# A change to a kernel

A Trainium2 kernel in Tile for eight cores. Each change is traced through the code before it is run; then its result is given, and at the end why.

## The inputs

From the reference program:

~~~python
kernel_name = 'mk_adaln_ffn_d2_seqx_r8_2c241c'
~~~

The reference program's inputs, by name, type and shape, before any split over the cores:

~~~text
x: bfloat16 [32, 128, 128]
cond_1024: bfloat16 [32, 128]
L0_ffn_W_gate: bfloat16 [128, 8]
L0_ffn_W1: bfloat16 [8, 128, 512]
L0_ffn_b1: bfloat16 [8, 512]
L0_ffn_W2: bfloat16 [8, 512, 128]
L0_ffn_b2: bfloat16 [8, 128]
L1_cond_w_W: bfloat16 [256, 256]
L1_cond_w_b: bfloat16 [256]
L1_cond_wx_W: bfloat16 [128, 128]
L1_cond_wx_b: bfloat16 [128]
L1_cond_wh_W: bfloat16 [128, 128]
L1_cond_wh_b: bfloat16 [128]
L1_ffn_router_w: bfloat16 [8, 128]
L1_ffn_w_fc: bfloat16 [8, 512, 128]
L1_ffn_w_proj: bfloat16 [8, 128, 512]
L1_ffn_shared_fc: bfloat16 [512, 128]
L1_ffn_shared_proj: bfloat16 [128, 512]
~~~

## The kernel

This version passes the check below.

~~~python
import bisect
import concourse.bass as bass
from concourse import mybir
AF = mybir.ActivationFunctionType
ALU = mybir.AluOpType
AX = mybir.AxisListType
f32 = mybir.dt.float32
bf16 = mybir.dt.bfloat16
f16 = mybir.dt.float16
ET = mybir.EngineType
S = 128
NB = 4
E8 = 8
L0T = [8, 8, 16, 32, 32, 32]
L1T = [32, 32, 32, 16, 8, 8]
STEP = 1189.0
LAT = 260.0
def input_shard_spec():
    return {
        "x": (("core_a", "core_b", "hbm"), None, None),
        "cond_1024": (("core_a", "core_b", "hbm"), None),
    }
class Op:
    __slots__ = ("eng", "dur", "fn", "deps", "start", "fin")
    def __init__(self, eng, dur, fn, deps=()):
        self.eng, self.dur, self.fn, self.deps = eng, dur, fn, [d for d in deps if d is not None]
        self.start = self.fin = None
class Timeline:
    def __init__(self):
        self.iv = []
    def fit(self, t, dur):
        i = bisect.bisect_left(self.iv, (t, t))
        if i > 0 and self.iv[i - 1][1] > t:
            t = self.iv[i - 1][1]
        while i < len(self.iv) and self.iv[i][0] < t + dur:
            t = max(t, self.iv[i][1])
            i += 1
        return t
    def add(self, a, b):
        bisect.insort(self.iv, (a, b))
class Sched:
    def __init__(self):
        self.tl = {e: Timeline() for e in ("pe", "act", "dve", "pool", "sp")}
        self.ops = []
        self.banks = {}
    def put(self, op, t):
        for d in op.deps:
            t = max(t, d.fin + (LAT if d.eng != op.eng else (130.0 if op.eng not in ("pe", "act") else 0.0)))
        t = self.tl[op.eng].fit(t, op.dur)
        op.start, op.fin = t, t + op.dur
        self.tl[op.eng].add(op.start, op.fin)
        self.ops.append(op)
        return op
    def fixed(self, op, t):
        op.start, op.fin = t, t + op.dur
        self.tl[op.eng].add(op.start, op.fin)
        self.ops.append(op)
        return op
    def late(self, op, t):
        op.start, op.fin = t, t + op.dur
        self.ops.append(op)
        return op
    def reserve(self, eng, a, b):
        self.tl[eng].add(a, b)
    def job(self, names, ops, t):
        best = None
        for nm in names:
            bk = self.banks.setdefault(nm, [])
            t0 = t
            gaps = [(-1e18, bk[0][0])] if bk else [(-1e18, 1e18)]
            for i in range(len(bk)):
                gaps.append((bk[i][1], bk[i + 1][0] if i + 1 < len(bk) else 1e18))
            for g0, g1 in gaps:
                tt = max(t0, g0 + LAT)
                if tt >= g1:
                    continue
                sim = {}
                cur = {}
                ok = True
                for op in ops:
                    s = tt
                    for d in op.deps:
                        f = sim[id(d)] if id(d) in sim else d.fin
                        s = max(s, f + (LAT if d.eng != op.eng else (130.0 if op.eng not in ("pe", "act") else 0.0)))
                    s = max(s, cur.get(op.eng, 0))
                    s = self.tl[op.eng].fit(s, op.dur)
                    sim[id(op)] = s + op.dur
                    cur[op.eng] = s + op.dur
                    if s + op.dur + LAT > g1:
                        ok = False
                        break
                if ok:
                    if best is None or s + op.dur < best[0]:
                        best = (s + op.dur, nm, tt)
                    break
        _, nm, tt = best
        prev = {}
        for op in ops:
            if op.eng in prev:
                op.deps.append(prev[op.eng])
            prev[op.eng] = op
            self.put(op, tt)
        bisect.insort(self.banks[nm], (min(o.start for o in ops), max(o.fin for o in ops)))
        return nm
def kernel(tc, ins, outs):
    nc = tc.nc
    out = outs[0]
    import contextlib
    with contextlib.ExitStack() as st:
        cp = st.enter_context(tc.sbuf_pool(name="c", bufs=1))
        pp = st.enter_context(tc.psum_pool(name="ps", bufs=1))
        def sb(name, shape, dt):
            return cp.tile(shape, dt, name=name)
        pe, act, dve, pool, sp = nc.tensor, nc.scalar, nc.vector, nc.gpsimd, nc.sync
        xo = sb("xo", [128, 4, 128], bf16)
        cb = sb("cb", [128, 4, 128], bf16)
        c4 = sb("c4", [4, 128], bf16)
        Wg = sb("Wg", [128, 8], bf16)
        b1 = sb("b1", [8, 512], bf16)
        b2 = sb("b2", [8, 128], bf16)
        W1 = sb("W1", [128, 8, 512], bf16)
        W2 = sb("W2", [128, 8, 512], bf16)
        Wx = sb("Wx", [128, 256], bf16)
        Wr = sb("Wr", [128, 256], bf16)
        wx = sb("wx", [128, 128], bf16)
        wh = sb("wh", [128, 128], bf16)
        bia = sb("bia", [1, 512], bf16)
        FCn = sb("FCn", [128, 9, 512], bf16)
        PJn = sb("PJn", [128, 9, 512], bf16)
        rw = sb("rw", [8, 128], bf16)
        If = sb("If", [128, 128], f32)
        Ib = sb("Ib", [128, 128], bf16)
        Ih = sb("Ih", [128, 128], f16)
        I8 = sb("I8", [128, 128], bf16)
        onesh = sb("onesh", [128, 512], f16)
        Dm = sb("Dm", [8, 8, 512], f16)
        dum = sb("dum", [128, 2], f32)
        D0a = sb("D0a", [128, 4, 2], f32)
        Zt = sb("Zt", [128, 4], f32)
        Hc = sb("Hc", [128, 4], f32)
        D0b = sb("D0b", [128, 4, 6], f32)
        D1b = sb("D1b", [128, 4, 6], f32)
        def bank(name):
            return pp.tile([128, 512], f32, name=name)
        ph, po, pc = bank("ph"), bank("po"), bank("pc")
        BK = {n: bank(n) for n in ("b0", "b1k", "b2k", "ya", "oa")}
        KW = dict(start=False, stop=True, skip_group_check=True)
        K1 = dict(start=True, stop=True, skip_group_check=True)
        prod = sb("prod", [128, 4, 128], f32)
        lg = sb("lg", [128, 4], f32)
        lga = sb("lga", [128, 8, 4], f32)
        cap = ins["cond_1024"][:, :]
        xT = sb("xT", [128, 128, 4], bf16)
        gx = sb("gx", [128, 4, 8], f32)
        r8 = sb("r8", [128, 4, 8], f32)
        rd = sb("rd", [128, 4, 8], f32)
        rT = sb("rT", [128, 8], bf16)
        nrT = sb("nrT", [128, 8], bf16)
        nWr = sb("nWr", [128, 256], bf16)
        nwh = sb("nwh", [128, 128], bf16)
        HS = sb("HS", [128, 129, 4, 6], f16)
        BIG = sb("BIG", [128, 4], f32)
        nH0 = sb("nH0", [128, 4], f32)
        sc = 1.0 / float(128.0 ** 0.5)
        ENG = {ET.PE, ET.Activation, ET.DVE, ET.Pool, ET.SP}
        st.enter_context(tc.manual_schedule(engines=ENG))
        if True:
            sp.dma_start(out=xo[:], in_=ins["x"][:, :, :].rearrange("b t d -> t b d"))
            act.dma_start(out=cb[:], in_=bass.AP(cap.tensor, cap.offset, [[0, 128], [128, 4], [1, 128]]))
            act.dma_start(out=Wg[:], in_=ins["L0_ffn_W_gate"][:, :])
            act.dma_start(out=c4[:], in_=cap)
            dve.memset(dum[:], 0.0)
            act.activation(dum[:, 0:1], dum[:, 1:2], AF.Exp)
            def ldW1(h):
                es = slice(4 * h, 4 * h + 4)
                sp.dma_start(out=W1[:, es, :], in_=ins["L0_ffn_W1"][es, :, :].rearrange("e d h -> d e h"))
            sp.dma_start(out=Wr[:], in_=ins["L1_cond_w_W"][128:256, :])
            ldW1(0)
            sp.dma_start(out=b1[:], in_=ins["L0_ffn_b1"][:, :])
            sp.dma_start(out=b2[:], in_=ins["L0_ffn_b2"][:, :])
            pool.memset(If[:], 0.0)
            pool.affine_select(out=If[:], in_=If[:], compare_op=ALU.not_equal, fill=1.0, base=0,
                               pattern=[[-1, 128]], channel_multiplier=1)
            dve.memset(onesh[:], 1.0)
            dve.memset(D0a[:], 0.0)
            dve.memset(D0b[:], 0.0)
            dve.memset(D1b[:], 0.0)
            dve.memset(D0b[:, :, 2], -1.0)
            dve.memset(D0b[:, :, 3], 1.0)
            dve.tensor_copy(Ib[:], If[:])
            pool.tensor_copy(Ih[:], If[:])
            pool.dma_start(out=bia[:, 0:256], in_=ins["L1_cond_w_b"][:].unsqueeze(0))
            pool.dma_start(out=bia[:, 256:384], in_=ins["L1_cond_wx_b"][:].unsqueeze(0))
            pool.dma_start(out=bia[:, 384:512], in_=ins["L1_cond_wh_b"][:].unsqueeze(0))
            dve.tensor_scalar(I8[:], If[:], 8.0, None, ALU.mult)
            for b in range(4):
                dve.scalar_tensor_tensor(prod[:, b, :], xo[:, b, :], sc, cb[:, b, :], ALU.mult, ALU.mult, accum_out=lg[:, b:b + 1])
            for b in range(4):
                pe.matmul(BK["b0"][:, 128 * b:128 * b + 128], xo[:, b, :], Ib[:], start=(b == 0), stop=True, skip_group_check=True)
            act.copy(xT[:].rearrange("p t b -> p b t"), BK["b0"][:].rearrange("p (b t) -> p b t", b=4))
            for b in range(4):
                pe.matmul(BK["b1k"][:, 8 * b:8 * b + 8], xT[:, :, b], Wg[:], start=(b == 0), stop=True, skip_group_check=True)
            pe.matmul(BK["b2k"][:, 128:132], c4[:], Ib[0:4, 0:4], **K1)
            for i in range(3):
                pe.matmul(BK["oa"][:], onesh[:, 0:128], onesh[:], **K1)
            pe.matmul(ph[:], bia[:, 0:128], onesh[0:1, :], **K1)
            pe.matmul(po[:], bia[:, 128:256], onesh[0:1, :], **K1)
            pe.matmul(pc[:, 0::2], bia[:, 384:512], onesh[0:1, 0:256], **K1)
            pe.matmul(pc[:, 1::2], bia[:, 256:384], onesh[0:1, 0:256], **KW)
            for i in range(3):
                pe.matmul(BK["oa"][:], onesh[:, 0:128], onesh[:], **K1)
        with tc.collective(replica_groups=[list(range(8))], shared_outs=[lga[:]], sems=1) as cc:
            (recv,) = cc.sems
            inc = cc.remote_dma_broadcast_einops(lga[:], lg[:], remote_sem=recv, repeat="R p f -> S p R f")
            pool.memset(W1[0:1, 4, 0:1], 0.0)
            pool.memset(W2[0:1, 0, 0:1], 0.0)
            pool.memset(W2[0:1, 4, 0:1], 0.0)
            ldW1(1)
            for h in range(2):
                es = slice(4 * h, 4 * h + 4)
                sp.dma_start(out=W2[:, es, :].rearrange("p e (k d) -> p e k d", k=4),
                             in_=ins["L0_ffn_W2"][es, :, :].rearrange("e (p k) d -> p e k d", k=4))
            sp.dma_start(out=wh[:], in_=ins["L1_cond_wh_W"][:, :])
            sp.dma_start(out=Wx[:], in_=ins["L1_cond_w_W"][0:128, :])
            sp.dma_start(out=wx[:], in_=ins["L1_cond_wx_W"][:, :])
            sp.dma_start(out=rw[:], in_=ins["L1_ffn_router_w"][:, :])
            sp.dma_start(out=FCn[:, 0:8, :].rearrange("p e (k d) -> p e k d", k=4),
                         in_=ins["L1_ffn_w_fc"][:, :, :].rearrange("e (p k) d -> p e k d", k=4))
            sp.dma_start(out=FCn[:, 8, :].rearrange("p (k d) -> p k d", k=4),
                         in_=ins["L1_ffn_shared_fc"][:, :].rearrange("(p k) d -> p k d", k=4))
            sp.dma_start(out=PJn[:, 0:8, :], in_=ins["L1_ffn_w_proj"][:, :, :].rearrange("e d h -> d e h"))
            sp.dma_start(out=PJn[:, 8, :], in_=ins["L1_ffn_shared_proj"][:, :])
            cc.wait_inc(recv, 16, acquire=[lga[:]])
        nmx = sb("nmx", [128, 1], f32)
        ea = sb("ea", [128, 32], f32)
        eo = sb("eo", [128, 4], f32)
        Z = sb("Z", [128, 1], f32)
        rZ = sb("rZ", [128, 1], f32)
        w = sb("w", [128, 4], f32)
        g = sb("g", [128, 4, 8], f32)
        gd = sb("gd", [128, 4, 8], f32)
        ge = sb("ge", [128, 4, 8], f32)
        gu = sb("gu", [128, 4, 8], f32)
        gs = sb("gs", [128, 4], f32)
        gr = sb("gr", [128, 4], f32)
        gw = sb("gw", [128, 4, 8], f32)
        rd2 = sb("rd2", [128, 4, 8], f32)
        m = sb("m", [128, 4, 8], f16)
        wm = sb("wm", [128, 4, 8], f16)
        mT = sb("mT", [8, 128, 4], f16)
        if True:
            dve.tensor_copy(gx[:], BK["b1k"][:, 0:32].rearrange("p (b e) -> p b e", e=8))
            for b in range(4):
                dve.max(r8[:, b, :], gx[:, b, :])
            dve.tensor_tensor(rd[:], gx[:], r8[:, :, 0:1].to_broadcast([128, 4, 8]), ALU.subtract)
            dve.tensor_tensor(rd2[:], gx[:], r8[:, :, 1:2].to_broadcast([128, 4, 8]), ALU.subtract)
            dve.tensor_reduce(nmx[:], lga[:].rearrange("p r b -> p (r b)"), AX.X, ALU.max, negate=True)
            dve.tensor_copy(Hc[:], BK["b2k"][:, 128:132])
            dve.tensor_scalar(nH0[:], Hc[:], -1.0, None, ALU.mult)
            dve.tensor_copy(HS[:, 0, :, 3], Hc[:])
            dve.tensor_tensor(BIG[:], nH0[:], Hc[:], ALU.max)
            dve.tensor_tensor(HS[:, 0, :, 5], HS[:, 0, :, 3], Hc[:], ALU.subtract)
            dve.tensor_scalar(D1b[:, :, 2], BIG[:], 1.0, 49152.0, ALU.max, ALU.mult)
            dve.tensor_scalar(D1b[:, :, 3], D1b[:, :, 2], -1.0, None, ALU.mult)
            act.activation(eo[:], lg[:], AF.Exp, bias=nmx[:])
            act.activation(ea[:], lga[:].rearrange("p r b -> p (r b)"), AF.Exp, bias=nmx[:], accum_out=Z[:])
            dve.tensor_tensor(gd[:], rd[:], eo[:].unsqueeze(2).to_broadcast([128, 4, 8]), ALU.mult)
            dve.reciprocal(rZ[:], Z[:])
            dve.tensor_scalar(w[:], eo[:], rZ[:], None, ALU.mult)
            act.activation(ge[:], gd[:], AF.Exp, scale=rZ[:])
            act.activation(dum[:, 0:1], dum[:, 1:2], AF.Sigmoid)
            for b in range(4):
                dve.scalar_tensor_tensor(gu[:, b, :], rd2[:, b, :], 0.0, ge[:, b, :], ALU.is_ge, ALU.mult, accum_out=gs[:, b:b + 1])
            dve.reciprocal(gr[:], gs[:])
            dve.tensor_tensor(gw[:], gu[:], w[:].unsqueeze(2).to_broadcast([128, 4, 8]), ALU.mult)
            dve.tensor_tensor(m[:], gu[:], gr[:].unsqueeze(2).to_broadcast([128, 4, 8]), ALU.mult)
            dve.tensor_tensor(wm[:], gw[:], gr[:].unsqueeze(2).to_broadcast([128, 4, 8]), ALU.mult)
            T0 = L0T[0]
            for b in range(4):
                pe.matmul(BK["ya"][0:8, T0 * b:T0 * b + T0], m[:, b, :], Ih[:, 0:T0], start=(b == 0), stop=True, skip_group_check=True)
            act.copy(mT[:, 0:T0, :].rearrange("p t b -> p b t"), BK["ya"][0:8, 0:4 * T0].rearrange("p (b t) -> p b t", b=4))
            def fD0():
                dve.tensor_tensor(Dm[:, :, 0:4 * T0], mT[:, 0:T0, :].rearrange("p t b -> p (t b)").unsqueeze(1).to_broadcast([8, 8, 4 * T0]),
                                  If[0:8, 0:8].unsqueeze(2).to_broadcast([8, 8, 4 * T0]), ALU.mult)
            act.mul(nWr[:], Wr[:], -1.0)
            act.mul(nwh[:], wh[:], -1.0)
        sc_ = Sched()
        x1h = sb("x1h", [128, 128, 4], bf16)
        x1l = sb("x1l", [128, 128, 4], bf16)
        GEN = ["b0", "b1k", "b2k"]
        NM0, NM1 = 4 * max(L0T), 4 * max(L1T)
        SET0 = [(sb(f"MV_{i}", [128, 8 * NM0], f16), sb(f"H0_{i}", [128, 32 * NM0], f16)) for i in range(2)]
        SET1 = [(sb(f"HB_{i}", [128, NM1], f16), sb(f"H2_{i}", [128, 36 * NM1], bf16), sb(f"YM_{i}", [128, 8, 128], bf16)) for i in range(2)]
        def mmd(ncol):
            return max(28.0, 2.0 + 0.84 * ncol)
        def l0_chunk(t0, T, tmin, prev=None, par=0):
            if prev is not None:
                tmin = max(tmin, prev.fin + LAT)
            n = 4 * T
            ne = min(4, 512 // n)
            G = min(32, 512 // n)
            tok = slice(t0, t0 + T)
            MV = SET0[par][0][:, 0:8 * n].rearrange("p (e n) -> p e n", n=n)
            H = SET0[par][1][:, 0:32 * n].rearrange("p (i n) -> p i n", n=n)
            vt = xT[:, tok, :].rearrange("p t b -> p (t b)")
            evM = {}
            dmo = []
            qn = min(n, 32)
            for q0 in range(4 * t0, 4 * t0 + n if t0 else 0, qn):
                def fD(q0=q0):
                    pool.tensor_tensor(Dm[:, :, q0:q0 + qn], mT[:].rearrange("p t b -> p (t b)")[:, q0:q0 + qn].unsqueeze(1).to_broadcast([8, 8, qn]),
                                       If[0:8, 0:8].unsqueeze(2).to_broadcast([8, 8, qn]), ALU.mult)
                dmo.append(sc_.put(Op("pool", 580.0, fD, [mto[t0]]), tmin))
            for e0 in range(0, 8, ne):
                if t0 == 0 and e0:
                    dmo.append(sc_.put(Op("dve", 335.0, fD0, [evM[0]]), tmin))
                hold = {}
                ops = []
                for e in range(e0, e0 + ne):
                    def fA(e=e, e0=e0, hold=hold):
                        seg = BK[hold["b"]][:, (e - e0) * n:(e - e0 + 1) * n].rearrange("p (t b) -> p t b", b=4)
                        for b in range(4):
                            pe.matmul(seg[:, :, b], wm[:, b, e:e + 1].to_broadcast([128, 128]), Ih[:, tok], start=(e == e0 and b == 0), stop=True, skip_group_check=True)
                    ops.append(Op("pe", 4 * mmd(T), fA))
                npe = len(ops)
                step_e = min(ne, max(1, 256 // n))
                for e in range(e0, e0 + ne, step_e):
                    def fB(e=e, e0=e0, hold=hold, step_e=step_e):
                        dve.tensor_tensor(MV[:, e:e + step_e, :], BK[hold["b"]][:, (e - e0) * n:(e - e0 + step_e) * n].rearrange("p (e n) -> p e n", n=n),
                                          vt.unsqueeze(1).to_broadcast([128, step_e, n]), ALU.mult)
                    o = Op("dve", 70 + 1.04 * step_e * n, fB, [ops[npe - 1]])
                    ops.append(o)
                    for j in range(step_e):
                        evM[e + j] = o
                hold["b"] = sc_.job(GEN, ops, tmin)
            ev = {}
            gE = G // 4
            for i0 in range(0, 32, G):
                hold = {}
                e0 = i0 // 4
                def fA(e0=e0, hold=hold):
                    bk = BK[hold["b"]]
                    for k in range(4):
                        for e in range(gE):
                            j = k * gE + e
                            pe.matmul(bk[:, j * n:(j + 1) * n], W1[:, e0 + e, k::4], MV[:, e0 + e, :], start=(t0 == 0 and j == 0), stop=True, skip_group_check=True)
                def fA2(e0=e0, hold=hold):
                    bk = BK[hold["b"]]
                    for k in range(4):
                        pe.matmul(bk[:, k * gE * n:(k + 1) * gE * n].rearrange("p (e n) -> p e n", n=n), b1[:, k::4], Dm[:, e0:e0 + gE, 4 * t0:4 * t0 + n], start=(t0 > 0 and k == 0), stop=True, skip_group_check=True)
                Hf = H[:, i0:i0 + G, :].rearrange("p i n -> p (i n)")
                def fB(Hf=Hf, hold=hold):
                    act.activation(Hf[:, 0:256], BK[hold["b"]][:, 0:256], AF.Relu)
                def fB2(Hf=Hf, hold=hold):
                    act.activation(Hf[:, 256:512], BK[hold["b"]][:, 256:512], AF.Relu)
                a = Op("pe", max(440.0, G * mmd(n)), fA, [evM[e0 + e] for e in range(gE)])
                a2 = Op("pe", 440.0, fA2, dmo)
                aa = [a2, a] if t0 else [a, a2]
                aa[1].deps.append(aa[0])
                b = Op("act", 275.0, fB, [aa[1]])
                b_ = Op("act", 275.0, fB2, [aa[1]])
                hold["b"] = sc_.job(GEN, aa + [b, b_], tmin)
                for i in range(i0, i0 + G):
                    ev[i] = b_
            ops = []
            def fI():
                y = BK["ya"]
                pe.matmul(y[:, 0:n], b2[:], mT[:, tok, :].rearrange("p t b -> p (t b)"), **K1)
                for b in range(4):
                    pe.matmul(y[:, 0:n].rearrange("p (t b) -> p t b", b=4)[:, :, b], xo[:, b, :], I8[:, tok], **KW)
            ops.append(Op("pe", mmd(n) + 4 * mmd(T), fI))
            for i0 in range(0, 32, min(G, 8)):
                def fY(i0=i0):
                    for i in range(i0, i0 + min(G, 8)):
                        j = i % G
                        k, e = j // gE, i // G * gE + j % gE
                        pe.matmul(BK["ya"][:, 0:n], W2[:, e, 128 * k:128 * k + 128], H[:, i, :], **KW)
                ops.append(Op("pe", min(G, 8) * mmd(n), fY, [ev[i0], ops[0]]))
            def fh():
                act.mul(x1h[:, tok, :].rearrange("p t b -> p (t b)"), BK["ya"][:, 0:n], 0.125)
            def fl():
                dve.scalar_tensor_tensor(x1l[:, tok, :].rearrange("p t b -> p (t b)"), BK["ya"][:, 0:n], 0.125,
                                         x1h[:, tok, :].rearrange("p t b -> p (t b)"), ALU.mult, ALU.subtract)
            oh = Op("act", 60 + 0.84 * n, fh, ops[1:])
            ol = Op("dve", 70 + 1.05 * n, fl, [oh])
            ops += [oh, ol]
            sc_.job(["ya"], ops, tmin)
            xh = x1h[:, tok, :].rearrange("p t b -> p (t b)")
            xl = x1l[:, tok, :].rearrange("p t b -> p (t b)")
            last = None
            a0 = t0
            while a0 < t0 + T:
                a1 = min(t0 + T, (a0 // 64 + 1) * 64)
                r0, k = a0 % 64, a1 - a0
                nn = 4 * k
                G0 = ph[:, 4 * a0:4 * a0 + nn]
                G1 = po[:, 4 * a0:4 * a0 + nn]
                C = pc[:, 8 * r0:8 * r0 + 2 * nn]
                xh = x1h[:, a0:a1, :].rearrange("p t b -> p (t b)")
                xl = x1l[:, a0:a1, :].rearrange("p t b -> p (t b)")
                deps = [oh]
                if a0 >= 64:
                    def fz(r0=r0, nn=nn, C=C):
                        dve.memset(C, 0.0)
                    z_ = sc_.put(Op("dve", 65 + 1.05 * nn, fz, [hdone[a1 - 65]]), hdone[a1 - 65].fin + LAT)
                    deps.append(z_)
                W3 = ((G0, 0, Wx[:, 0:128]), (G1, 128, Wx[:, 128:256]), (C[:, 1::2], 256, wx[:]))
                def fP(a0=a0, nn=nn, W3=W3, C=C, xh=xh):
                    one = onesh[0:1, 0:nn]
                    for d, w0, w in W3:
                        if a0 >= 64 and w0 == 256:
                            pe.matmul(d, bia[:, w0:w0 + 128], one, **KW)
                        pe.matmul(d, w, xh, **KW)
                    if a0 >= 64:
                        pe.matmul(C[:, 0::2], bia[:, 384:512], one, **KW)
                def fP2(W3=W3, xl=xl):
                    for d, w0, w in W3:
                        pe.matmul(d, w, xl, **KW)
                p1 = sc_.put(Op("pe", (5 if a0 >= 64 else 3) * mmd(nn), fP, deps), tmin)
                p_ = sc_.put(Op("pe", 3 * mmd(nn), fP2, [p1, ol]), tmin)
                if last is None or p_.fin > last.fin:
                    last = p_
                a0 = a1
            return last
        dm1 = sb("dm1", [1, 1], f32)
        def step(t, B):
            hi, nlo = HS[:, t, :, 3], HS[:, t, :, 5]
            r = t % 64
            hid = ph[:, 4 * t:4 * t + 4]
            og = po[:, 4 * t:4 * t + 4]
            cx = pc[:, 8 * r:8 * r + 8]
            cxv = cx.rearrange("p (b two) -> p b two", two=2)
            c = cxv[:, :, 0]
            def f_pe():
                pe.matmul(og, Wr[:, 128:256], hi, **KW)
                pe.matmul(og, nWr[:, 128:256], nlo, **KW)
                pe.matmul(hid, Wr[:, 0:128], hi, **KW)
                pe.matmul(hid, nWr[:, 0:128], nlo, **KW)
                pe.matmul(c, wh[:], hi, **KW)
                pe.matmul(c, nwh[:], nlo, **KW)
            sc_.late(Op("pe", 180.0, f_pe), B)
            sc_.reserve("pe", B - 10, B + 185)
            def f_sig():
                act.activation(Zt[:], og, AF.Sigmoid, scale=-1.0)
                act.activation(D0a[:, :, 1], hid, AF.Sigmoid)
            sc_.late(Op("act", 110.0, f_sig), B + 227)
            def f_th():
                act.activation(D1b[:].rearrange("p b s -> p s b")[:, 0::4, :], cxv[:, :, 1].unsqueeze(1).to_broadcast([128, 2, 4]), AF.Tanh)
            sc_.late(Op("act", 58.0, f_th), B + 709)
            sc_.reserve("act", B + 210, B + 350)
            sc_.reserve("act", B + 690, B + 770)
            def f_z():
                dve.tensor_scalar(D0b[:].rearrange("p b s -> p s b")[:, 1::4, :], Zt[:].unsqueeze(1).to_broadcast([128, 2, 4]), 1e-30, -1.0, ALU.max, ALU.mult)
                dve.tensor_tensor_scan(cx, D0a[:].rearrange("p a b -> p (a b)"), cx, 0.0, ALU.mult, ALU.add)
                dve.scalar_tensor_tensor(D1b[:].rearrange("p b s -> p s b")[:, 1::4, :], Zt[:].unsqueeze(1).to_broadcast([128, 2, 4]), 1.0, Hc[:].unsqueeze(1).to_broadcast([128, 2, 4]), ALU.subtract, ALU.mult)
                dve.reciprocal(D0b[:, :, 4], D0b[:, :, 1])
                dve.tensor_copy(dm1[0:1, 0:1], D0b[0:1, 3, 4:5])
            sc_.late(Op("dve", 310.0, f_z), B + 433)
            def f_u():
                dve.tensor_tensor_scan(HS[:, t + 1, :, :].rearrange("p b s -> p (b s)"), D0b[:].rearrange("p b s -> p (b s)"),
                                       D1b[:].rearrange("p b s -> p (b s)"), 0.0, ALU.mult, ALU.add)
            sc_.late(Op("dve", 100.0, f_u), B + 940)
            sc_.reserve("dve", B + 420, B + 1045)
            def f_h():
                pool.tensor_tensor(Hc[:], HS[:, t + 1, :, 3], HS[:, t + 1, :, 5], ALU.subtract)
            sc_.reserve("pool", B + 1180, B + 1360)
            sc_.late(Op("pool", 150.0, f_h), B + 1195)
        def hfin(t, B):
            o = Op("dve", 100.0, None)
            o.start, o.fin = B + 940, B + 1040
            return o
        def fmT():
            for b in range(4):
                pe.matmul(BK["oa"][0:8, 128 * b:128 * b + 128], m[:, b, :], Ih[:], start=(b == 0), stop=True, skip_group_check=True)
        mtp = Op("pe", 440.0, fmT)
        mto = {}
        jm = [mtp]
        for i in range(1, len(L0T)):
            ts = slice(sum(L0T[:i]), sum(L0T[:i + 1]))
            def fmTe(ts=ts):
                act.copy(mT[:, ts, :].rearrange("p t b -> p b t"), BK["oa"][0:8, :].rearrange("p (b t) -> p b t", b=4)[:, :, ts])
            mto[ts.start] = Op("act", 60 + 3.4 * L0T[i], fmTe, [mtp])
            jm.append(mto[ts.start])
        Tn = [(sum(L0T[:i]), L0T[i]) for i in range(len(L0T))]
        cur = 0.0
        rdy = l0_chunk(Tn[0][0], Tn[0][1], 0.0)
        sc_.job(["oa"], jm, rdy.fin)
        l0f = [rdy]
        hdone = {}
        for i, (t0, T) in enumerate(Tn):
            start = max(cur, rdy.fin + 200)
            for s in range(T):
                step(t0 + s, start + s * STEP)
                hdone[t0 + s] = hfin(t0 + s, start + s * STEP)
            cur = start + T * STEP
            if i + 1 < len(Tn):
                l0f.append(l0_chunk(Tn[i + 1][0], Tn[i + 1][1], max(0.0, l0f[0].fin - 300.0), l0f[i - 1] if i >= 1 else None, (i + 1) % 2))
                rdy = l0f[-1]
                print("chunk", i, start, "next ready", rdy.fin, "end", cur)
        FCT = sb("FCT", [128, 9, 512], bf16)
        PJT = sb("PJT", [128, 9, 512], bf16)
        tr = {}
        for nm, src, dst in (("f", FCn, FCT), ("p", PJn, PJT)):
            for e in (8, 0, 1, 2, 3, 4, 5, 6, 7):
                hold = {}
                def fA(nm=nm, src=src, e=e, hold=hold):
                    bk = BK[hold["b"]]
                    for k in range(4):
                        i_ = src[:, e, 128 * k:128 * k + 128] if nm == "f" else src[:, e, k::4]
                        pe.matmul(bk[:, 128 * k:128 * k + 128], i_, Ib[:], start=(k == 0), stop=True, skip_group_check=True)
                ops = [Op("pe", 450.0, fA)]
                for h in range(2):
                    def fB(dst=dst, e=e, hold=hold, h=h):
                        act.copy(dst[:, e, 256 * h:256 * h + 256], BK[hold["b"]][:, 256 * h:256 * h + 256])
                    ops.append(Op("act", 275.0, fB, [ops[0]]))
                hold["b"] = sc_.job(GEN, ops, 10000.0)
                tr[(nm, e)] = ops[-1]
        NC1 = len(L1T)
        hold_r = {}
        def fRa():
            pe.matmul(BK[hold_r["b"]][:, 0:8], rw[:], Ib[0:8, 0:8], **K1)
        def fRb():
            act.copy(rT[:], BK[hold_r["b"]][:, 0:8])
            act.mul(nrT[:], BK[hold_r["b"]][:, 0:8], -1.0)
        ra = Op("pe", 30.0, fRa)
        rb = Op("act", 120.0, fRb, [ra])
        hold_r["b"] = sc_.job(GEN, [ra, rb], 8000.0)
        OUT = [sb(f"OUT{i}", [128, 128], bf16) for i in range(NC1)]
        EV = [sb(f"EV{i}", [128, 8, 128], bf16) for i in range(NC1)]
        ov = out[:, :, :].rearrange("(r b) t d -> r t b d", b=4)
        def l1_chunk(ci, t0, T, prev, cc):
            n = 4 * T
            G = min(36, 512 // n)
            hd = hdone[t0 + T - 1]
            tmin = hd.fin
            if prev is not None:
                tmin = max(tmin, prev.fin + LAT)
            tk = slice(t0 + 1, t0 + T + 1)
            lt = sb(f"lt{ci}", [n, 8], f32)
            l8 = sb(f"l8{ci}", [n, 8], f32)
            nb = sb(f"nb{ci}", [n, 1], f32)
            sg = sb(f"sg{ci}", [n, 8], f32)
            mm_ = sb(f"mm{ci}", [n, 8], f32)
            par = ci % 2
            HB = SET1[par][0][:, 0:n]
            YM = SET1[par][2][0:n]
            H2 = SET1[par][1][:, 0:36 * n].rearrange("p (i n) -> p i n", n=n)
            hold = {}
            def fA(hold=hold):
                bk = BK[hold["b"]]
                pe.matmul(bk[0:n, 0:8], HS[:, tk, :, 3], rT[:], **K1)
                pe.matmul(bk[0:n, 0:8], HS[:, tk, :, 5], nrT[:], **KW)
            a = Op("pe", 120.0, fA, [hd])
            def fB(hold=hold):
                dve.tensor_copy(lt[:], BK[hold["b"]][0:n, 0:8])
                dve.max(l8[:], lt[:])
                dve.scalar_tensor_tensor(nb[:], l8[:, 0:1], -1.0, l8[:, 1:2], ALU.mult, ALU.subtract)
            b = Op("dve", 450.0, fB, [a])
            hold["b"] = sc_.job(GEN, [a, b], tmin)
            def fpk():
                dve.tensor_tensor(HB.rearrange("p (t b) -> p t b", b=4), HS[:, tk, :, 3], HS[:, tk, :, 5], ALU.subtract)
            o0 = sc_.put(Op("dve", 70 + 1.05 * n, fpk, [hd]), tmin)
            def fC():
                act.activation(sg[:], lt[:], AF.Sigmoid, bias=nb[:], scale=2.0)
            c = sc_.put(Op("act", 100.0, fC, [b]), tmin)
            def fD():
                dve.scalar_tensor_tensor(mm_[:], lt[:], l8[:, 1:2], sg[:], ALU.is_ge, ALU.mult)
            d = sc_.put(Op("dve", 80.0, fD, [c]), tmin)
            tiles = [(8, k) for k in range(4)] + [(e, k) for e in range(8) for k in range(4)]
            ev = {}
            for i0 in range(0, 36, G):
                grp = tiles[i0:i0 + G]
                hold = {}
                ng = len(grp) * n
                def fA(grp=grp, hold=hold):
                    bk = BK[hold["b"]]
                    for j, (e, k) in enumerate(grp):
                        pe.matmul(bk[:, j * n:(j + 1) * n], FCT[:, e, 128 * k:128 * k + 128], HB, start=(j == 0), stop=True, skip_group_check=True)
                a = Op("pe", min(840.0, len(grp) * mmd(n)), fA, [o0] + [tr[("f", e)] for e, k in grp])
                def fC(i0=i0, grp=grp):
                    h = H2[:, i0:i0 + len(grp), :].rearrange("p e n -> p (e n)")
                    dve.tensor_tensor(h, h, h, ALU.mult)
                jb = [a]
                for c0 in range(0, ng, 256):
                    c1 = min(ng, c0 + 256)
                    def fB(i0=i0, c0=c0, c1=c1, grp=grp, hold=hold):
                        act.activation(H2[:, i0:i0 + len(grp), :].rearrange("p e n -> p (e n)")[:, c0:c1], BK[hold["b"]][:, c0:c1], AF.Relu)
                    jb.append(Op("act", 62 + 0.83 * (c1 - c0), fB, [a]))
                b = jb[-1]
                hold["b"] = sc_.job(GEN, jb, tmin)
                c = sc_.put(Op("dve", 55 + 0.53 * ng, fC, [b]), tmin)
                for j in range(len(grp)):
                    ev[i0 + j] = c
            def fI():
                o = BK["oa"]
                pe.matmul(o[0:n, 0:128], x1h[:, t0:t0 + T, :].rearrange("p t b -> p (t b)"), Ib[:], **K1)
                pe.matmul(o[0:n, 0:128], x1l[:, t0:t0 + T, :].rearrange("p t b -> p (t b)"), Ib[:], **KW)
            def fS():
                for i in range(4):
                    pe.matmul(BK["oa"][0:n, 0:128], H2[:, i, :], PJT[:, 8, 128 * i:128 * i + 128], **KW)
            ops = [Op("pe", 2 * mmd(128), fI)]
            ops.append(Op("pe", 4 * mmd(128), fS, [ops[0], ev[3], tr[("p", 8)]]))
            if n > 32:
                for e0 in range(0, 8, 4):
                    hold = {}
                    jb = []
                    for e in range(e0, e0 + 4):
                        def fO(e=e, e0=e0, hold=hold):
                            for k in range(4):
                                pe.matmul(BK[hold["b"]][0:n, 128 * (e - e0):128 * (e - e0) + 128], H2[:, 4 + 4 * e + k, :], PJT[:, e, 128 * k:128 * k + 128],
                                          start=(e == e0 and k == 0), stop=True, skip_group_check=True)
                        jb.append(Op("pe", 4 * mmd(128), fO, [ev[4 + 4 * e + k] for k in range(4)] + [tr[("p", e)]]))
                    for e in range(e0, e0 + 4, 2):
                        def fY(e=e, e0=e0, hold=hold):
                            dve.tensor_tensor(YM[:, e:e + 2, :], BK[hold["b"]][0:n, 128 * (e - e0):128 * (e - e0) + 256].rearrange("p (e d) -> p e d", d=128),
                                              mm_[:, e:e + 2].unsqueeze(2).to_broadcast([n, 2, 128]), ALU.mult)
                        jb.append(Op("dve", 330.0, fY, [jb[3], d]))
                    hold["b"] = sc_.job(GEN, jb, tmin)
                    for e in range(e0, e0 + 4, 2):
                        def fQ(e=e):
                            for j in (e, e + 1):
                                pe.matmul(BK["oa"][0:n, 0:128], Ib[0:n, 0:n], YM[:, j, :], **KW)
                        ops.append(Op("pe", 2 * mmd(128), fQ, [ops[0], jb[4 + (e - e0) // 2]]))
            else:
                mh = sb(f"mh{ci}", [n, 8], f16)
                MS = sb(f"MS{ci}", [128, 8 * n], f32)
                YT = sb(f"YT{ci}", [128, 8, n], bf16)
                def fE():
                    dve.tensor_copy(mh[:], mm_[:])
                e_ = sc_.put(Op("dve", 70.0, fE, [d]), tmin)
                hold = {}
                def fM(hold=hold):
                    for e in range(8):
                        pe.matmul(BK[hold["b"]][:, e * n:(e + 1) * n], mh[:, e:e + 1].to_broadcast([n, 128]), Ih[0:n, 0:n],
                                  start=(e == 0), stop=True, skip_group_check=True)
                def fMe(hold=hold):
                    act.copy(MS[:], BK[hold["b"]][:, 0:8 * n])
                ma = Op("pe", 8 * mmd(n), fM, [e_])
                mb = Op("act", 62 + 0.83 * 8 * n, fMe, [ma])
                hold["b"] = sc_.job(GEN, [ma, mb], tmin)
                hold = {}
                jb = []
                for e in range(8):
                    def fO(e=e, hold=hold):
                        for k in range(4):
                            pe.matmul(BK[hold["b"]][:, n * e:n * e + n], PJT[:, e, 128 * k:128 * k + 128], H2[:, 4 + 4 * e + k, :],
                                      start=(e == 0 and k == 0), stop=True, skip_group_check=True)
                    jb.append(Op("pe", 4 * mmd(n), fO, [ev[4 + 4 * e + k] for k in range(4)] + [tr[("p", e)]]))
                for e0 in range(0, 8, 4):
                    def fY(e0=e0, hold=hold):
                        dve.tensor_tensor(YT[:, e0:e0 + 4, :].rearrange("p e n -> p (e n)"), BK[hold["b"]][:, n * e0:n * e0 + 4 * n], MS[:, n * e0:n * e0 + 4 * n], ALU.mult)
                    jb.append(Op("dve", 200.0, fY, [jb[7], mb]))
                hold["b"] = sc_.job(GEN, jb, tmin)
                for e0 in range(0, 8, 4):
                    def fQ(e0=e0):
                        for j in range(e0, e0 + 4):
                            pe.matmul(BK["oa"][0:n, 0:128], YT[:, j, :], Ib[:], **KW)
                    ops.append(Op("pe", 4 * mmd(128), fQ, [ops[0], jb[8 + e0 // 4]]))
            def fZ():
                act.copy(OUT[ci][0:n, :], BK["oa"][0:n, 0:128])
            ops.append(Op("act", 170.0, fZ, ops[1:]))
            sc_.job(["oa"], ops, tmin)
            def fG():
                inc = cc.remote_dma_broadcast_einops(EV[ci][0:n], OUT[ci][0:n], remote_sem=cc.sems[ci], repeat="R p f -> S p R f")
                cc.wait_inc(cc.sems[ci], inc, acquire=[EV[ci][0:n]])
                for b in range(4):
                    q = (sp, act)[b % 2] if ci == NC1 - 1 else sp
                    q.dma_start(out=ov[:, t0:t0 + T, b, :].rearrange("r t d -> t r d"), in_=EV[ci][b:n:4])
            sc_.put(Op("pool", 400.0, fG, [ops[-1]]), tmin)
            return ops[-1]
        Tm = [(sum(L1T[:i]), L1T[i]) for i in range(len(L1T))]
        with tc.collective(replica_groups=[list(range(8))], shared_outs=[e[:] for e in EV], sems=NC1) as cc:
            fins = []
            for ci, (t0, T) in enumerate(Tm):
                fins.append(l1_chunk(ci, t0, T, fins[ci - 2] if ci >= 2 else None, cc))
                print("L1", ci, "h ready", hdone[t0 + T - 1].fin, "done", fins[-1].fin)
            order = sorted(range(len(sc_.ops)), key=lambda i: (sc_.ops[i].start, i))
            for i in order:
                sc_.ops[i].fn()
~~~

## The check

Each version is built for the chip and then run in the instruction-level simulator with its race detector on. The run must end, and the outputs must be finite and agree with the reference within bounds. A version can fail by a data race, a semaphore race, a deadlock, NaN or inf, wrong values, a read of memory that it has not written, or a refusal by the build. The simulator fills memory that was never written with NaN and refuses most reads of bytes that still belong to an earlier tile. Tile gives a tile its slot at its first write; tiles of one tag take their slots in the order in which the code first writes them, while other ready work may be reordered; a deadlock over slots is found when the kernel is built. The race detector takes semaphore waits and drains, with what follows from them, as order. Queue order serves between TensorE's matmuls and transposes, except in the row-tile case below; on another engine it does not order a compute instruction's write after an earlier compute instruction's read, whatever the distance. It also counts as data races, when nothing orders them, two engines on one PSUM bank and 32-partition quadrant, reads included; two matmuls from different row tiles of one tiling mode into one bank and quadrant; and two Pool instructions in which different Q7 cores both read or both write the same 16 partitions, the cores being counted from each operand's start partition. A wait on an engine's compute instruction covers its earlier compute instructions. Most reads of SBUF or PSUM bytes last written under another tensor's name are refused, padding included.

## Change 1, to the kernel above

~~~diff
--- before.py
+++ after.py
@@ -168,7 +168,6 @@
             sp.dma_start(out=xo[:], in_=ins["x"][:, :, :].rearrange("b t d -> t b d"))
             act.dma_start(out=cb[:], in_=bass.AP(cap.tensor, cap.offset, [[0, 128], [128, 4], [1, 128]]))
             act.dma_start(out=Wg[:], in_=ins["L0_ffn_W_gate"][:, :])
-            act.dma_start(out=c4[:], in_=cap)
             dve.memset(dum[:], 0.0)
             act.activation(dum[:, 0:1], dum[:, 1:2], AF.Exp)
             def ldW1(h):
@@ -178,6 +177,7 @@
             ldW1(0)
             sp.dma_start(out=b1[:], in_=ins["L0_ffn_b1"][:, :])
             sp.dma_start(out=b2[:], in_=ins["L0_ffn_b2"][:, :])
+            sp.dma_start(out=c4[:], in_=cap)
             pool.memset(If[:], 0.0)
             pool.affine_select(out=If[:], in_=If[:], compare_op=ALU.not_equal, fill=1.0, base=0,
                                pattern=[[-1, 128]], channel_multiplier=1)
@@ -189,28 +189,30 @@
             dve.memset(D0b[:, :, 3], 1.0)
             dve.tensor_copy(Ib[:], If[:])
             pool.tensor_copy(Ih[:], If[:])
-            pool.dma_start(out=bia[:, 0:256], in_=ins["L1_cond_w_b"][:].unsqueeze(0))
-            pool.dma_start(out=bia[:, 256:384], in_=ins["L1_cond_wx_b"][:].unsqueeze(0))
-            pool.dma_start(out=bia[:, 384:512], in_=ins["L1_cond_wh_b"][:].unsqueeze(0))
             dve.tensor_scalar(I8[:], If[:], 8.0, None, ALU.mult)
             for b in range(4):
                 dve.scalar_tensor_tensor(prod[:, b, :], xo[:, b, :], sc, cb[:, b, :], ALU.mult, ALU.mult, accum_out=lg[:, b:b + 1])
             for b in range(4):
                 pe.matmul(BK["b0"][:, 128 * b:128 * b + 128], xo[:, b, :], Ib[:], start=(b == 0), stop=True, skip_group_check=True)
             act.copy(xT[:].rearrange("p t b -> p b t"), BK["b0"][:].rearrange("p (b t) -> p b t", b=4))
+            for i in range(2):
+                pe.matmul(BK["oa"][:], onesh[:, 0:128], onesh[:], **K1)
             for b in range(4):
                 pe.matmul(BK["b1k"][:, 8 * b:8 * b + 8], xT[:, :, b], Wg[:], start=(b == 0), stop=True, skip_group_check=True)
-            pe.matmul(BK["b2k"][:, 128:132], c4[:], Ib[0:4, 0:4], **K1)
-            for i in range(3):
+            for i in range(2):
                 pe.matmul(BK["oa"][:], onesh[:, 0:128], onesh[:], **K1)
             pe.matmul(ph[:], bia[:, 0:128], onesh[0:1, :], **K1)
             pe.matmul(po[:], bia[:, 128:256], onesh[0:1, :], **K1)
             pe.matmul(pc[:, 0::2], bia[:, 384:512], onesh[0:1, 0:256], **K1)
             pe.matmul(pc[:, 1::2], bia[:, 256:384], onesh[0:1, 0:256], **KW)
+            pe.matmul(BK["b2k"][:, 128:132], c4[:], Ib[0:4, 0:4], **K1)
             for i in range(3):
                 pe.matmul(BK["oa"][:], onesh[:, 0:128], onesh[:], **K1)
         with tc.collective(replica_groups=[list(range(8))], shared_outs=[lga[:]], sems=1) as cc:
             (recv,) = cc.sems
+            pool.dma_start(out=bia[:, 0:256], in_=ins["L1_cond_w_b"][:].unsqueeze(0))
+            pool.dma_start(out=bia[:, 256:384], in_=ins["L1_cond_wx_b"][:].unsqueeze(0))
+            pool.dma_start(out=bia[:, 384:512], in_=ins["L1_cond_wh_b"][:].unsqueeze(0))
             inc = cc.remote_dma_broadcast_einops(lga[:], lg[:], remote_sem=recv, repeat="R p f -> S p R f")
             pool.memset(W1[0:1, 4, 0:1], 0.0)
             pool.memset(W2[0:1, 0, 0:1], 0.0)
@@ -252,9 +254,9 @@
             dve.tensor_copy(gx[:], BK["b1k"][:, 0:32].rearrange("p (b e) -> p b e", e=8))
             for b in range(4):
                 dve.max(r8[:, b, :], gx[:, b, :])
+            dve.tensor_reduce(nmx[:], lga[:].rearrange("p r b -> p (r b)"), AX.X, ALU.max, negate=True)
             dve.tensor_tensor(rd[:], gx[:], r8[:, :, 0:1].to_broadcast([128, 4, 8]), ALU.subtract)
             dve.tensor_tensor(rd2[:], gx[:], r8[:, :, 1:2].to_broadcast([128, 4, 8]), ALU.subtract)
-            dve.tensor_reduce(nmx[:], lga[:].rearrange("p r b -> p (r b)"), AX.X, ALU.max, negate=True)
             dve.tensor_copy(Hc[:], BK["b2k"][:, 128:132])
             dve.tensor_scalar(nH0[:], Hc[:], -1.0, None, ALU.mult)
             dve.tensor_copy(HS[:, 0, :, 3], Hc[:])
@@ -278,7 +280,7 @@
             T0 = L0T[0]
             for b in range(4):
                 pe.matmul(BK["ya"][0:8, T0 * b:T0 * b + T0], m[:, b, :], Ih[:, 0:T0], start=(b == 0), stop=True, skip_group_check=True)
-            act.copy(mT[:, 0:T0, :].rearrange("p t b -> p b t"), BK["ya"][0:8, 0:4 * T0].rearrange("p (b t) -> p b t", b=4))
+            dve.tensor_copy(mT[:, 0:T0, :].rearrange("p t b -> p b t"), BK["ya"][0:8, 0:4 * T0].rearrange("p (b t) -> p b t", b=4))
             def fD0():
                 dve.tensor_tensor(Dm[:, :, 0:4 * T0], mT[:, 0:T0, :].rearrange("p t b -> p (t b)").unsqueeze(1).to_broadcast([8, 8, 4 * T0]),
                                   If[0:8, 0:8].unsqueeze(2).to_broadcast([8, 8, 4 * T0]), ALU.mult)
@@ -469,12 +471,13 @@
             o = Op("dve", 100.0, None)
             o.start, o.fin = B + 940, B + 1040
             return o
-        def fmT():
-            for b in range(4):
+        jm = []
+        for b in range(4):
+            def fmT(b=b):
                 pe.matmul(BK["oa"][0:8, 128 * b:128 * b + 128], m[:, b, :], Ih[:], start=(b == 0), stop=True, skip_group_check=True)
-        mtp = Op("pe", 440.0, fmT)
+            mtp = Op("pe", 120.0, fmT)
+            jm.append(mtp)
         mto = {}
-        jm = [mtp]
         for i in range(1, len(L0T)):
             ts = slice(sum(L0T[:i]), sum(L0T[:i + 1]))
             def fmTe(ts=ts):
@@ -484,7 +487,7 @@
         Tn = [(sum(L0T[:i]), L0T[i]) for i in range(len(L0T))]
         cur = 0.0
         rdy = l0_chunk(Tn[0][0], Tn[0][1], 0.0)
-        sc_.job(["oa"], jm, rdy.fin)
+        sc_.job(["oa"], jm, rdy.fin + 500.0)
         l0f = [rdy]
         hdone = {}
         for i, (t0, T) in enumerate(Tn):
~~~

### Trace

1. The diff in order.
 - `act.dma_start(out=c4[:], in_=cap)` leaves the ACT queue and returns on SP after `b2`. It touches c4 [4,128].
 - The three `pool.dma_start` lines that fill `bia` [1,512] leave the setup part and return as the first Pool instructions after `(recv,) = cc.sems`.
 - Two warming matmuls into `BK["oa"]` are added before the gate matmuls, and the loop after them drops from 3 to 2.
 - The c4 matmul into `BK["b2k"]` columns 128 to 131 moves behind the pc matmuls.
 - The `nmx` reduction moves ahead of `rd` and `rd2`.
 - The first-chunk copy into `mT[:, 0:8, :]` moves from ACT to DVE.
 - `fmT` becomes four ops of 120 ns, all in `jm`.
 - The job for `oa` starts at `rdy.fin + 500.0`.

2. c4: does its writer still come before its reader? `sp.dma_start(out=c4[:], in_=cap)` is written after the `b2` load and before `pe.matmul(BK["b2k"][:, 128:132], c4[:], Ib[0:4, 0:4], **K1)`. c4 is [4,128] and the identity slice is [4,4], so the output is [128,4], as before. The load has equal source and destination dtypes and no transpose, so SP can issue it. Tile supplies the wait from the written order. This closes.

3. bia: who writes it before its first read? After the change the only lines that write it are `pool.dma_start(out=bia[:, 0:256], ...)`, `bia[:, 256:384]` and `bia[:, 384:512]`, all inside `with tc.collective(replica_groups=[list(range(8))], shared_outs=[lga[:]], sems=1) as cc:`.

4. Four reads of bia, in code order, stand ahead of that block:
 - `pe.matmul(ph[:], bia[:, 0:128], onesh[0:1, :], **K1)`
 - `pe.matmul(po[:], bia[:, 128:256], onesh[0:1, :], **K1)`
 - `pe.matmul(pc[:, 0::2], bia[:, 384:512], onesh[0:1, 0:256], **K1)`
 - `pe.matmul(pc[:, 1::2], bia[:, 256:384], onesh[0:1, 0:256], **KW)`

 These four lines are context in the diff, left in the setup part. The diff moves the loads past them and does not move the matmuls.

5. Could dependency tracking reorder the load ahead of the matmul? Dependencies follow the access history in written order. When the ph matmul is traced, bia has no earlier writer, so there is no read-after-write edge. When the loads are traced later, the recorded reads give a write-after-read edge: the load waits for the matmul. That edge points the wrong way for the data. In addition, `tc.manual_schedule(engines=ENG)` names all five engines, so the written order is kept on each queue.

6. Could some earlier tile or write cover bia's 512 bf16 values, 1024 bytes on partition 0? The pool `c` has `bufs=1`, and bia is created once by `sb("bia", [1, 512], bf16)`. There is no memset on it; the memsets touch dum, If, onesh, D0a, D0b, D1b, W1 and W2. A tile gets its slot at its first write, and here the first access is a read. The first trip, the matmul on `bia[:, 0:128]`, therefore reads bytes that no instruction has written under that name. The other three do the same for columns 128 to 256, 384 to 512 and 256 to 384. This follows to a failure on every schedule.

7. What would follow from the values? ph, po and pc hold the biases of the recurrence, and every step adds onto them with `KW`. NaN-filled bytes would spread to all outputs, but the read of unwritten memory comes first.

8. Later reads of bia, in `fP` for `a0 >= 64`, come after the loads in emission order, so those alone would be in order.

9. Warming matmuls: `BK["oa"]` is written with start=True from onesh, and `dve.memset(onesh[:], 1.0)` is above. Nothing reads those values before `fmT` writes with start at b=0. TensorE writes to one bank serve in queue order, the row-tile case apart, and the stationary operands of these matmuls all start at partition 0. This closes.

10. b2k: its start=True now follows the pc matmuls, in another bank. The reader `dve.tensor_copy(Hc[:], BK["b2k"][:, 128:132])` comes later in code. This closes.

11. Pool loads in the collective: they precede `inc = cc.remote_dma_broadcast_einops(...)` and carry no use of `recv`, so the count of 16 in `cc.wait_inc(recv, 16, ...)` is unaffected. No semaphore fault appears there.

12. nmx: the reduction reads lga after `wait_inc` with `acquire=[lga[:]]`, and nmx is first read by the two Exp activations. The two subtractions do not touch it. This closes.

13. mT copy on DVE: it reads PSUM `ya` [8,32] fp32 and writes f16 into SBUF, legal for VectorE, which reads PSUM at any dtype. Its readers `fD0` and `fI` are emitted later, and Tile adds the waits, including DVE to DVE. This closes.

14. fmT split: b=0 uses start=True, and b=1 to 3 use start=False with bits clear in disjoint 128-column ranges, so they overwrite. The Trainium skill's PSUM page states that a matmul without the first flag overwrites where the bit is clear. The ACT copies depend on `mtp`, now the b=3 op, and `job` chains same-engine ops, so b=3 is last. Other PE work may fall between them, but the `oa` job comes before any L1 job on that bank. The later start time likely changes placement only: each `fD` has `mto[t0]` as a dependency, and its key exists by then; `fI`, which reads `mT` too, has no such dependency, so its order rests on the placement. This likely closes.

15. Weighing: the c4, warming, mT and fmT changes hold. The bia loads are written after the four matmuls that consume them, on every schedule, so the first matmul into ph is expected to be refused as a read of memory never written. NaN in the outputs would be only the downstream form of the same fault.

Verdict before the run: it reads memory that it has not written, or goes out of bounds (chance of passing: 3 in 100).

### Result

The version read memory that it had not written, or went out of bounds.

~~~text
concourse.bass_interp.WorkerFailure: Worker process crashed during simulation: 1 (exit code 1), 2 (exit code 1), 3 (exit code 1), 4 (exit code 1), 5 (exit code 1), 6 (exit code 1), 7 (exit code 1), 8 (exit code 1)
Worker 1 raised RuntimeError: Attempt to read data for sbuf tensor bia_112 (id: 18) accessed memory that's uninitialized
(The other workers' errors are in this exception's `raised`, and on stderr.)
~~~

## Trying a fix

Steps 3 to 6 found this fault: the uninitialized sbuf tensor bia_112 (id 18) is `bia`, whose loads follow its four matmuls. The matmuls must follow all three loads; moving them, with the PE lines behind them, keeps the loads' new Pool place and the PE order.

~~~diff
--- before.py
+++ after.py
@@ -202,4 +202,9 @@
             for i in range(2):
                 pe.matmul(BK["oa"][:], onesh[:, 0:128], onesh[:], **K1)
+        with tc.collective(replica_groups=[list(range(8))], shared_outs=[lga[:]], sems=1) as cc:
+            (recv,) = cc.sems
+            pool.dma_start(out=bia[:, 0:256], in_=ins["L1_cond_w_b"][:].unsqueeze(0))
+            pool.dma_start(out=bia[:, 256:384], in_=ins["L1_cond_wx_b"][:].unsqueeze(0))
+            pool.dma_start(out=bia[:, 384:512], in_=ins["L1_cond_wh_b"][:].unsqueeze(0))
             pe.matmul(ph[:], bia[:, 0:128], onesh[0:1, :], **K1)
             pe.matmul(po[:], bia[:, 128:256], onesh[0:1, :], **K1)
@@ -209,9 +214,4 @@
             for i in range(3):
                 pe.matmul(BK["oa"][:], onesh[:, 0:128], onesh[:], **K1)
-        with tc.collective(replica_groups=[list(range(8))], shared_outs=[lga[:]], sems=1) as cc:
-            (recv,) = cc.sems
-            pool.dma_start(out=bia[:, 0:256], in_=ins["L1_cond_w_b"][:].unsqueeze(0))
-            pool.dma_start(out=bia[:, 256:384], in_=ins["L1_cond_wx_b"][:].unsqueeze(0))
-            pool.dma_start(out=bia[:, 384:512], in_=ins["L1_cond_wh_b"][:].unsqueeze(0))
             inc = cc.remote_dma_broadcast_einops(lga[:], lg[:], remote_sem=recv, repeat="R p f -> S p R f")
             pool.memset(W1[0:1, 4, 0:1], 0.0)
~~~

Each matmul on `bia` now follows its load, so Tile makes TensorE wait for it. TensorE keeps its order, and the loads wait for nothing that TensorE does, so no cycle forms. No tile or count changes, and `recv` still gains 16. The later collective already holds matmuls. What remains is a second fault behind the first, in the split `fmT` or in local loads beside the broadcast, which seems unlikely. Chance of passing: 86 in 100.

The patched version passed the check.

The run confirms that the refused read is gone and that no second fault shows in the simulator; the patched version was not run on a chip. The patch cures the fault: the three loads now stand ahead of the four matmuls. Each matmul needs only the load that fills the columns it reads, so the words "must follow all three loads" above ask for more than the fault requires. It gives up no line of the change, only the place of the PE lines outside the collective block. Putting the loads back above `pe.matmul(ph[:], ...)` would be another mend.

## Why change 1 failed

Tile takes dependencies from the written order, so in straight code a read gets no data dependency on a write that stands below it. In the first kernel the three loads stood in the setup part above the matmuls, and that gave the read-after-write order.

A chip would be harmed too (not run): by the code, the matmuls would take whatever bytes bia's slot held, and the recurrent sums in `ph` and `po`, and those in `pc` for the first 64 tokens, build on those biases; from token 64 on, `fz` zeroes the columns of `pc` and `fP` adds the biases again, after the loads.

The trace in hindsight. The forecast before the first run was right. Step 4 decided it by placing the four reads ahead of the loads; steps 5 and 6 closed the ways out, an earlier writer or a reordering.

Step 10 holds: the b2k matmul follows the pc matmuls, in another bank, and the patched version keeps that order. Recounting 1024 bytes, four reads and three loads gives the same numbers. One detail of step 6 is false: its list of what the memsets touch leaves out `dve.memset(C, 0.0)` in `fz`, which writes `pc`. No memset touches bia, so the step's conclusion stands.

The result settles that the refusal of unwritten bytes comes before any NaN in an output, as step 7 said. Step 5 leans partly on a guess about `manual_schedule`, whose code is not printed; the written-order dependencies suffice without it.

To carry over. When a load is moved into a later block, list every read of its destination and check that each read that needs the loaded values still stands, in the code, after the load of the bytes it reads, since Tile takes dependencies from that order.
